# A change to a kernel

A Trainium2 kernel in raw Bass. Each change is traced through the code before it is run; then its result is given, and at the end why.

## The inputs

From the reference program:

~~~python
kernel_name = 'mk_prb_d1_jaxref_r4_4adf6a'
~~~

The reference program's inputs, by name, type and shape:

~~~text
L0_attn_x: float32 [1, 2048, 512]
L0_attn_x_q: float32 [1, 1, 512]
L0_attn_x_k: float32 [1, 1, 512]
L0_attn_x_v: float32 [1, 1, 512]
L0_attn_Wq: float32 [512, 512]
L0_attn_Wk: float32 [512, 512]
L0_attn_Wv: float32 [512, 512]
L0_attn_emb0: float32 [1, 1, 512]
L0_attn_emb1: float32 [1, 1, 512]
L0_ffn_Wr: float32 [64, 512]
L0_ffn_router_bias: float32 [64]
L0_ffn_affinity: float32 [64, 4]
L0_ffn_te_W1: float32 [256, 512]
L0_ffn_te_b1: float32 [256]
L0_ffn_te_W2: float32 [4, 256]
L0_ffn_te_b2: float32 [4]
L0_ffn_Wg: float32 [64, 512, 128]
L0_ffn_Wu: float32 [64, 512, 128]
L0_ffn_Wd: float32 [64, 128, 512]
L0_ffn_Sg: float32 [2, 512, 512]
L0_ffn_Su: float32 [2, 512, 512]
L0_ffn_Sd: float32 [2, 512, 512]
~~~

## The kernel

This version passes the check below. Parts that the changes do not touch are left out, as marked.

~~~python
from contextlib import ExitStack, contextmanager
import concourse.bass as bass
from concourse import mybir
ALU = mybir.AluOpType
# ... lines 5 to 10 stand in the diff
U32 = mybir.dt.uint32
P = 128
N = 2048
D = 512
DC = D // P
NT = N // P
CH = 512
NCH = N // CH
TPC = CH // P
H = 8
DH = D // H
VW = DH + 1
E = 64
K = 4
F = 128
NS = 8
SLOTS = NT * NS
SCORES_FREE, PROBS_FREE, SUMS_FREE, ROWS_FREE = 2, 4, 2, 2
WCOLS = DC * 2 * F + D
EPS = 1e-5
THRESHOLD = 0.001
ND = 4
assert (K * N + E * (P - 1)) // P <= SLOTS <= P
ROW_E0, ROW_E1, ROW_AFF, ROW_RB, ROW_B2 = 0, D, 2 * D, 2 * D + ND * E, 2 * D + ND * E + E
# ... lines 35 to 37 left out
def at_least(eng, sem, value):
    if not (isinstance(value, int) and value <= 0):
        eng.wait_ge(sem, value)
class Own:
    def __init__(self, eng, sem):
        self.eng, self.sem, self.base, self.n = eng, sem, 0, 0
    def mark(self, ins):
        ins.then_inc(self.sem, 1)
        self.n += 1
    def wait(self):
        self.eng.wait_ge(self.sem, self.base + self.n)
    def step(self, ins):
        self.mark(ins)
        self.wait()
    @contextmanager
    def loop(self, trips, per_trip, first=0):
# ... lines 54 to 59 left out
def slot_steps(step, loop):
    for f in range(NS + 1):
        step(0, f, 0)
    with loop(NT - 2) as i:
        for f in range(1, NS + 1):
            step(i * NS, f, i)
    for f in range(1, NS):
# ... lines 67 to 125 stand in the diff
        ident = sb("ident", [P, P])
        iota_e = sb("iota_e", [P, E])
        iota_s = sb("iota_s", [P, P], F16)
        tok_i = sb("tok_i", [P, NT])
        part_i = sb("part_i", [P, 1])
        before = sb("before", [P, P], BF16)
# ... lines 132 to 152 left out
        eid_row = sb("eid_row", [1, SLOTS], I32)
        slotf = sb("slotf", [P, K, NT])
        sloti = sb("sloti", [P, NT, K], U32)
        hii = sb("hii", [P, K, NT], I32)
        hif = sb("hif", [P, K, NT])
        lof = sb("lof", [P, K, NT])
# ... lines 159 to 168 stand in the diff
        dve_own, act_own, pool_own = sem("dve_own"), sem("act_own"), sem("pool_own")
        consts = sem("consts")
        var_eps, rstd_ok, xn_ok, xn_out = sem("var_eps"), sem("rstd_ok"), sem("xn_ok"), sem("xn_out")
        xT_ps, xT_ok, xm_ok = sem("xT_ps"), sem("xT_ok"), sem("xm_ok")
        lg_ps, h1_ps, h1_ok, h1b_ok, z_ps, z_ok, z_exp = (sem(n) for n in (
            "lg_ps", "h1_ps", "h1_ok", "h1b_ok", "z_ps", "z_ok", "z_exp"))
        lg_shift, lg_exp, onehot_ok, rank_ps, count_ps = (sem(n) for n in (
            "lg_shift", "lg_exp", "onehot_ok", "rank_ps", "count_ps"))
        pair_ok, list_ps, eid_ok, eid_ps, idx_ok, eidrow_ok, route_read = (sem(n) for n in (
# ... lines 178 to 193 stand in the diff
        block = ctx.enter_context(nc.Block())
        chunks = list(range(NCH))[::-1]
        units = [(hh, c) for hh in range(2) for c in chunks]
        pairs = [(v, p) for v, (_, c) in enumerate(units) for p in range(2 * (c + 1))]
        NU, NP = len(units), len(pairs)
        first_pair = [min(n for n, (w, _) in enumerate(pairs) if w == v) for v in range(NU)]
        def last_of(v):
            return first_pair[v] + 2 * (units[v][1] + 1)
# ... lines 202 to 204 left out
        def _(sp):
            xv = x.rearrange("(t p) d -> p t d", p=P)
            for g in range(NCH):
                sp.dma_start(xs[:, g * TPC:(g + 1) * TPC, :], xv[:, g * TPC:(g + 1) * TPC, :]).then_inc(x_in[g], 16)
            sp.dma_start(cols_sb[:, :], cols).then_inc(cols_in, 16)
            sp.dma_start(wr_sb, wr).then_inc(wr_in, 16)
            sp.dma_start(te1_sb, te1).then_inc(te_in, 16)
            sp.dma_start(te2_sb[:, :, :], te2).then_inc(te_in, 16)
            for m in range(3):
                sp.dma_start(wq_sb[:, m], wqkv[m]).then_inc(w_in[m], 16)
            sp.dma_start(rows_sb[:, :], rows.to_broadcast([P, ROW_COLS])).then_inc(rows_in, 16)
            xnv = xn_dram.rearrange("(t p) d -> p t d", p=P)
# ... lines 217 to 257 stand in the diff
                sp.dma_start(ov[:, c * TPC:(c + 1) * TPC, :], acc[:, c * TPC:(c + 1) * TPC, :]).then_inc(fin_out, 16)
            sp.wait_ge(fin_out, 16 * NCH)
        @block.gpsimd
        def _(pool):
            own = Own(pool, pool_own)
            own.mark(pool.memset(ident[:, :], 0.0))
            own.mark(pool.memset(ones_b[:, :], 1.0))
            own.mark(pool.memset(before[:, :], 1.0))
# ... lines 266 to 272 stand in the diff
            own.step(pool.iota(part_i[:, :], [[0, 1]], base=0, channel_multiplier=1, allow_small_or_imprecise_dtypes=True))
            own.step(pool.affine_select(out=ident[:, :], in_=ident[:, :], compare_op=ALU.not_equal, fill=1.0, base=0,
                                        pattern=[[-1, P]], channel_multiplier=1))
            pool.affine_select(out=before[:, :], in_=before[:, :], compare_op=ALU.is_gt, fill=0.0, base=0,
                               pattern=[[1, P]], channel_multiplier=-1).then_inc(consts, 1)
            for g in range(NCH):
# ... lines 279 to 282 left out
            for c in range(NCH):
                pool.wait_ge(xT_ok, (c + 1) * TPC)
                if c:
                    pool.wait_ge(mixed[1], c)
# ... lines 287 to 296 left out
            def gather(s, r):
                own.step(pool.tensor_copy(idx_now[:, r:r + 1], idx[:, bass.ds(s, 1)]))
                pool.nop(nofuse=True)
                pool.indirect_dma_start(out=xg[:, r, :], out_offset=None, in_=xn_dram,
                                        in_offset=bass.IndirectOffsetOnAxis(ap=idx_now[:, r:r + 1], axis=0)).then_inc(
                    xg_in[r], 16)
            pool.wait_ge(xn_out, 16 * NCH)
            pool.wait_ge(idx_ok, 1)
# ... lines 305 to 307 left out
            def step(base, f, i):
                s = base + f
                if f and (not isinstance(s, int) or s + 3 < SLOTS):
                    pool.wait_ge(gt_ps, s)
                    gather(s + 3, (f + 3) % 4)
            slot_steps(step, lambda n: own.loop(n, NS, 1))
            pool.wait_ge(y_out[0], 16 * SLOTS // 2)
            pool.wait_ge(y_out[1], 16 * SLOTS // 2)
            pool.wait_ge(sh_ps, SLOTS)
            def gather_rows(m, q):
                pool.wait_ge(combined, m * TPC + (q - 1 + ROWS_FREE))
                own.step(pool.tensor_copy(idx_now[:, q % 2 * K:q % 2 * K + K], sloti[:, bass.ds(m * -TPC + (NT - TPC + q), 1), :].rearrange("p t k -> p (t k)")))
                pool.nop(nofuse=True)
                for k in range(K):
                    pool.indirect_dma_start(
                        out=yrows[:, q % 2, k, :], out_offset=None, in_=y_dram,
                        in_offset=bass.IndirectOffsetOnAxis(ap=idx_now[:, q % 2 * K + k:q % 2 * K + k + 1], axis=0)).then_inc(
                        yrows_in[q % 2], 16)
            with own.loop(H // 2, TPC) as m:
                for v, (hh, c) in enumerate(units):
                    if v % NCH < 2:
                        gather_rows(m, 2 * hh + v % NCH)
                    for q in range(2):
                        n = first_pair[v] + 2 * c + q
                        pool.wait_ge(p_ok, m * NP + (n + 1 + SCORES_FREE))
# ... lines 333 to 340 left out
        def _(act):
            own = Own(act, act_own)
            for t in range(NT):
                act.wait_ge(xT_ps, t + 1)
                act.activation(xnT[:, :, 1 + t * P:1 + (t + 1) * P], psum[:, t % 2, :].rearrange("p (c n) -> p c n", c=DC),
                               ACT.Copy).then_inc(xT_ok, 1)
            act.wait_ge(h1_ps, 1)
            act.wait_ge(cols_in, 16)
            for j in range(2):
                g = act.activation(h1[:, j:j + 1], psum[:, 6, j:j + 1], ACT.Gelu, bias=cols_sb[:, COL_B1 + j:COL_B1 + j + 1],
                                   scale=1.0 / N)
            g.then_inc(h1_ok, 1)
            def values(c):
# ... lines 354 to 399 stand in the diff
                    o = first_column(units[v][1], p)
                    act.wait_ge(s_ps, m * NP + (n + 1))
                    act.wait_ge(pv_ps, m * NP + (n + 1))
                    act.activation(pr[:, n % 4, :, o:CH], psum[:, 2 * (n % 2):2 * (n % 2) + 2, o:CH], ACT.Exp,
                                   scale=4.0).then_inc(p_ok, 1)
        @block.tensor
        def _(pe):
            pe.wait_ge(consts, 1)
            for t in range(NT):
                pe.wait_ge(xn_ok, t + 1)
                at_least(pe, xT_ok, t - 1)
                for d in range(DC):
                    mm = pe.transpose(psum[:, t % 2, d * P:(d + 1) * P], xs[:, t, d * P:(d + 1) * P], ident[:, :])
                mm.then_inc(xT_ps, 1)
            pe.wait_ge(wr_in, 16)
            pe.wait_ge(xT_ok, NT)
            for t in range(NT):
                for d in range(DC):
                    mm = pe.matmul(psum[:, 4 + t // 8, (t % 8) * E:(t % 8 + 1) * E], xnT[:, d, 1 + t * P:1 + (t + 1) * P],
# ... lines 419 to 422 left out
            for j in range(2):
                for d in range(DC):
                    mm = pe.matmul(psum[:, 6, j:j + 1], te1_sb[:, d, j * P:(j + 1) * P], xm[:, 0, d:d + 1],
                                   start=d == 0, stop=d == DC - 1)
            mm.then_inc(h1_ps, 1)
            def project(c):
                for m in range(3):
                    pe.wait_ge(w_in[m], 16)
                    pe.wait_ge(vmixed if m == 2 else mixed[m], c + 1)
                    for n in range(DC):
# ... lines 433 to 440 left out
                        for d in range(DC):
                            if m < 2:
                                mm = pe.matmul(psum[:, u % 4, :], wq_sb[:, m, d, n * P:(n + 1) * P], mix[:, m, d, :],
                                               start=d == 0, stop=d == DC - 1)
                            else:
                                mm = pe.matmul(psum[:, u % 4, :], mix[:, 2, d, n * P:(n + 1) * P], wq_sb[:, 2, d, :],
# ... lines 447 to 450 left out
            for j in range(2):
                mm = pe.matmul(psum[:, 7, 0:ND], h1b[:, j, :], te2_sb[:, j, :], start=j == 0, stop=j == 1)
# ... lines 453 to 455 left out
            for m, w in ((0, before), (1, ones_b)):
                for b in range(2):
                    for k in range(K):
                        mm = pe.matmul(psum[:, 4 + 2 * m + b, :], w[:, :], oh[:, k, b * 8:(b + 1) * 8, :].rearrange("p t e -> p (t e)"),
                                       start=k == 0, stop=k == K - 1)
                mm.then_inc(count_ps if m else rank_ps, 1)
            project(2)
            for n in range(K * NT):
                pe.wait_ge(pair_ok, n + 1)
                mm = pe.matmul(psum[:, 4, 0:P], list_a[:, n % 4, :], list_b[:, n % 4, :], start=n == 0, stop=n == K * NT - 1)
                mm.then_inc(list_ps, 1)
            pe.wait_ge(eid_ok, 1)
            pe.matmul(psum[0:1, 6, 0:P], eid[:, :], ident[:, :], start=True, stop=True).then_inc(eid_ps, 1)
# ... lines 469 to 526 stand in the diff
                    v, p = pairs[n]
# ... lines 528 to 538 stand in the diff
                    v, p = pairs[n]
                    hh, c = units[v]
                    pe.wait_ge(p_ok, m * NP + (n + 1 + SCORES_FREE))
                    if p >= 2 * c:
# ... lines 543 to 545 left out
                    for j in range(2):
                        o = max(2 * p + j - TPC * c, 0) * P
                        mm = pe.matmul(psum[0:VW, 4 + v % 2, o:CH], vst[:, hh, 2 * p + j, :], pr[:, n % 4, j, o:CH],
                                       start=2 * p + j == 0, stop=2 * p + j == TPC * (c + 1) - 1)
                    mm.then_inc(pv_ps, 1)
                def back(v):
                    pe.wait_ge(oT_ok, m * NU + (v + 1 + SUMS_FREE))
                    pe.wait_ge(o_read, m * NU + (v + 1))
                    for t in range(TPC):
                        mm = pe.transpose(psum[:, 6 + v % 2, t * VW:(t + 1) * VW], osb[:, t * P:(t + 1) * P], ident[0:VW, 0:VW])
# ... lines 556 to 566 left out
        def _(dve):
# ... lines 568 to 586 left out
            dve.tensor_tensor(xm[:, 0, :], xm[:, 0, :], xm[:, 1, :], ALU.add).then_inc(xm_ok, 1)
            def shift_mix(m, c):
                dve.wait_ge(xx_ok, c + 1)
                if c:
                    dve.wait_ge(proj_ps, (c - 1) * 3 * DC + (m + 1) * DC)
                for d in range(DC):
                    ins = dve.scalar_tensor_tensor(mix[:, m, d], xx[:, d], cols_sb[:, m * DC + d:m * DC + d + 1],
                                                   xnT[:, d, c * CH + 1:(c + 1) * CH + 1], ALU.mult, ALU.add)
                ins.then_inc(mixed[m], 1)
            def trigger(m, c):
                for n in range(DC):
                    u = c * 3 * DC + m * DC + n
                    dve.wait_ge(proj_ps, u + 1)
                    own.mark(dve.tensor_scalar(low, psum[:, u % 4, :], THRESHOLD, 0.5, ALU.is_gt, ALU.subtract))
# ... lines 601 to 608 stand in the diff
            dve.wait_ge(h1_ok, 1)
            for j in range(2):
                ins = dve.tensor_copy(h1b[:, j, :], h1[:, j:j + 1].to_broadcast([P, P]))
            ins.then_inc(h1b_ok, 1)
# ... lines 613 to 619 left out
            dve.tensor_scalar(td[:, 8:9], td[:, 10:11], -1.0, None, ALU.mult).then_inc(z_ok, 1)
# ... lines 621 to 642 left out
            for k in range(K):
                ins = dve.tensor_tensor(oh[:, k], iota_e[:, :].unsqueeze(1).to_broadcast([P, NT, E]),
# ... lines 645 to 687 left out
            def pair(n):
# ... lines 689 to 691 left out
                dve.tensor_scalar(list_b[:, n % 4, :], iota_s[:, :], hif[:, k, t:t + 1], tok_i[:, t:t + 1],
                                  ALU.is_equal, ALU.mult).then_inc(pair_ok, 1)
# ... lines 694 to 696 left out
            for n in range(K * NT):
                pair(n)
            dve.wait_ge(list_ps, K * NT)
            dve.tensor_copy(idx[:, :], psum[:, 4, 0:P]).then_inc(idx_ok, 1)
            dve.wait_ge(eid_ps, 1)
# ... lines 702 to 744 stand in the diff
            dve.nop(nofuse=True).then_inc(o_read, SUMS_FREE)
            dve.nop(nofuse=True).then_inc(o_ps, 1)
            dve.nop(nofuse=True).then_inc(combined, ROWS_FREE)
            for c in chunks:
                dve.wait_ge(acc_in[c], 16)
            def combine(m, q):
                tile = m * -TPC + (NT - TPC + q)
                dve.wait_ge(yrows_in[q % 2], m * (16 * K * 2) + 16 * K * (q // 2 + 1))
                dst = acc[:, bass.ds(tile, 1), :].rearrange("p a d -> p (a d)")
                for k in range(K):
                    ins = dve.scalar_tensor_tensor(dst, yrows[:, q % 2, k, :], wgt[:, k, bass.ds(tile, 1)], dst, ALU.mult, ALU.add)
                    if k < K - 1:
                        own.step(ins)
                ins.then_inc(combined, 1)
                dve.wait_ge(combined, m * TPC + (q + 1 + ROWS_FREE))
            with own.loop(H // 2, NU * 2 + TPC * (K - 1)) as m:
                for v, (hh, c) in enumerate(units):
# ... lines 762 to 782 stand in the diff
        dve.tensor_scalar(xs[:, t, :], xs[:, t, :], mv[:, t, 0:1], rstd[:, t:t + 1], ALU.subtract, ALU.mult).then_inc(xn_ok, 1)
def kernel(**inputs):
    import numpy as np
    import concourse.bacc as bacc
# ... lines 787 to 819 left out
~~~

## The check

Each version is built for the chip and then run in the instruction-level simulator with its race detector on. The run must end, and the outputs must be finite and agree with the reference within bounds. A version can fail by a data race, a semaphore race, a deadlock, NaN or inf, wrong values, a read of memory that it has not written, or a refusal by the build. The simulator fills memory that was never written with NaN and refuses most reads of bytes that still belong to an earlier tile.

## Change 1, to the kernel above

~~~diff
--- before.py
+++ after.py
@@ -5,6 +5,7 @@
 ACT = mybir.ActivationFunctionType
 AX_X = mybir.AxisListType.X
 F32 = mybir.dt.float32
+F32R = mybir.dt.float32r
 BF16 = mybir.dt.bfloat16
 F16 = mybir.dt.float16
 I32 = mybir.dt.int32
@@ -67,59 +68,17 @@
         step((NT - 1) * NS, f, NT - 1)
 def build(nc, x, wqkv, cols, rows, wr, te1, te2, wshared, wexperts, out):
     with ExitStack() as ctx:
-        def sb(name, shape, dt=F32):
-            return ctx.enter_context(nc.sbuf_tensor(name, shape, dt))
+        def sb(name, shape, dt=F32, phase=ctx):
+            return phase.enter_context(nc.sbuf_tensor(name, shape, dt))
         def sem(name):
             return ctx.enter_context(nc.semaphore(name))
         xn_dram = nc.dram_tensor("xn_dram", [N, D], F32, kind="Internal").ap()
         part_dram = nc.dram_tensor("part_dram", [NT, P, D], F32, kind="Internal").ap()
         y_dram = nc.dram_tensor("y_dram", [SLOTS * P, D], F32, kind="Internal").ap()
+        q_dram = nc.dram_tensor("q_dram", [D, N], BF16, kind="Internal").ap()
+        k_dram = nc.dram_tensor("k_dram", [D, N], BF16, kind="Internal").ap()
+        v_dram = nc.dram_tensor("v_dram", [H, P, NT, VW], F32, kind="Internal").ap()
         y_slots = y_dram.rearrange("(s p) d -> s p d", p=P)
-        reg_a = sb("reg_a", [P, NS * WCOLS])
-        wq_sb = reg_a[:, 0:3 * DC * D].rearrange("p (m c n) -> p m c n", m=3, c=DC)
-        mix = reg_a[:, 3 * DC * D:6 * DC * D].rearrange("p (m c n) -> p m c n", m=3, c=DC)
-        sw = reg_a[:, :].rearrange("p (u n) -> p u n", u=NS)
-        acc = reg_a[:, 0:NT * D].rearrange("p (t d) -> p t d", t=NT)
-        yrows = reg_a[:, NT * D:NT * D + 2 * K * D].rearrange("p (b k d) -> p b k d", b=2, k=K)
-        reg_b = sb("reg_b", [P, NT * D])
-        xs = reg_b[:, :].rearrange("p (t d) -> p t d", t=NT)
-        lg = reg_b[:, 0:1024].rearrange("p (t e) -> p t e", t=NT)
-        lb = reg_b[:, 1024:2048].rearrange("p (t e) -> p t e", t=NT)
-        ex = reg_b[:, 2048:3072].rearrange("p (t e) -> p t e", t=NT)
-        pos = reg_b[:, 3072:4096].rearrange("p (t e) -> p t e", t=NT)
-        prod = reg_b[:, 4096:5120].rearrange("p (t e) -> p t e", t=NT)
-        oh = reg_b[:, 5120:7168].bitcast(BF16).rearrange("p (k t e) -> p k t e", k=K, t=NT)
-        cum = reg_b[:, 7168:8192].rearrange("p (t e) -> p t e", t=NT)
-        ew = reg_b[:, 0:4 * WCOLS].rearrange("p (r n) -> p r n", r=4)
-        xg = reg_b[:, 4 * WCOLS:4 * WCOLS + 4 * D].rearrange("p (r d) -> p r d", r=4)
-        reg_c = sb("reg_c", [P, 4608])
-        xx = reg_c[:, 0:DC * CH].rearrange("p (c n) -> p c n", c=DC)
-        low = reg_c[:, 2048:2304].bitcast(BF16)
-        high = reg_c[:, 2304:2560].bitcast(BF16)
-        te1_sb = reg_c[:, 2560:3584].rearrange("p (c n) -> p c n", c=DC)
-        wr_sb = reg_c[:, 3584:3840].rearrange("p (c n) -> p c n", c=DC)
-        h1b = reg_c[:, 3840:4096].rearrange("p (j n) -> p j n", j=2)
-        list_a = reg_c[:, 4096:4352].bitcast(F16).rearrange("p (r n) -> p r n", r=4)
-        list_b = reg_c[:, 4352:4608].bitcast(F16).rearrange("p (r n) -> p r n", r=4)
-        xgT = reg_c[:, 0:1024].rearrange("p (b c n) -> p b c n", b=2, c=DC)
-        xst = reg_c[:, 1024:1536].rearrange("p (c n) -> p c n", c=DC)
-        sg = reg_c[:, 1536:1792].rearrange("p (u n) -> p u n", u=2)
-        hb = reg_c[:, 1792:2048].rearrange("p (u n) -> p u n", u=2)
-        hT = reg_c[:, 2048:2304].rearrange("p (u n) -> p u n", u=2)
-        ysb = reg_c[:, 2304:3328].rearrange("p (b n) -> p b n", b=2)
-        psh = reg_c[:, 3328:3840]
-        xt = reg_c[:, 3840:4352]
-        pr = reg_c[:, 0:4096].rearrange("p (r j n) -> p r j n", r=4, j=2)
-        xo = reg_c[:, 4096:4352].rearrange("p (t d) -> p t d", t=TPC)
-        rden = reg_c[:, 4352:4356]
-        XW = N + 8
-        xnT_t = sb("xnT", [P, DC * XW])
-        xnT = xnT_t[:, :].rearrange("p (c n) -> p c n", c=DC)
-        keys = xnT_t[:, 0:N].bitcast(BF16).rearrange("p (h n) -> p h n", h=2)
-        vst = xnT_t[:, N:N + 2 * NT * VW].rearrange("p (h t v) -> p h t v", h=2, t=NT)
-        osb = xnT_t[0:VW, N + 2 * NT * VW:N + 2 * NT * VW + CH]
-        bits = [sb("qbits", [P, DC, N], BF16), sb("kbits", [P, DC, N], BF16)]
-        vals = sb("vals", [P, NT, H * VW])
         rows_sb = sb("rows_sb", [P, ROW_COLS])
         cols_sb = sb("cols_sb", [P, COL_COLS])
         te2_sb = sb("te2_sb", [P, 2, ND])
@@ -159,10 +118,64 @@
         idx = sb("idx", [P, SLOTS], U32)
         idx_now = sb("idx_now", [P, 2 * K], U32)
         psum = ctx.enter_context(nc.psum_tensor("psum", [P, 8, CH], F32))
+        with ExitStack() as front:
+            reg_b = sb("reg_b", [P, NT * D], phase=front)
+            reg_c = sb("reg_c", [P, 4608], phase=front)
+            XW = N + 8
+            xnT = sb("xnT", [P, DC, XW], phase=front)
+            reg_a = sb("reg_a", [P, 6 * DC * D], phase=front)
+            bits = [sb("qbits", [P, DC, N], BF16, front), sb("kbits", [P, DC, N], BF16, front)]
+            vals = sb("vals", [P, H, NT, VW], phase=front)
+        wq_sb = reg_a[:, 0:3 * DC * D].rearrange("p (m c n) -> p m c n", m=3, c=DC)
+        mix = reg_a[:, 3 * DC * D:6 * DC * D].rearrange("p (m c n) -> p m c n", m=3, c=DC)
+        xs = reg_b[:, :].rearrange("p (t d) -> p t d", t=NT)
+        lg = reg_b[:, 0:1024].rearrange("p (t e) -> p t e", t=NT)
+        lb = reg_b[:, 1024:2048].rearrange("p (t e) -> p t e", t=NT)
+        ex = reg_b[:, 2048:3072].rearrange("p (t e) -> p t e", t=NT)
+        pos = reg_b[:, 3072:4096].rearrange("p (t e) -> p t e", t=NT)
+        prod = reg_b[:, 4096:5120].rearrange("p (t e) -> p t e", t=NT)
+        oh = reg_b[:, 5120:7168].bitcast(BF16).rearrange("p (k t e) -> p k t e", k=K, t=NT)
+        cum = reg_b[:, 7168:8192].rearrange("p (t e) -> p t e", t=NT)
+        xx = reg_c[:, 0:DC * CH].rearrange("p (c n) -> p c n", c=DC)
+        te1_sb = reg_c[:, 2560:3584].rearrange("p (c n) -> p c n", c=DC)
+        wr_sb = reg_c[:, 3584:3840].rearrange("p (c n) -> p c n", c=DC)
+        h1b = reg_c[:, 3840:4096].rearrange("p (j n) -> p j n", j=2)
+        list_a = reg_c[:, 2048:2304].bitcast(F16).rearrange("p (r n) -> p r n", r=4)
+        list_b = reg_c[:, 2304:2560].bitcast(F16).rearrange("p (r n) -> p r n", r=4)
+        low, high = reg_c[:, 4096:4352].bitcast(BF16), reg_c[:, 4352:4608].bitcast(BF16)
+        with ExitStack() as middle:
+            sraw = sb("sraw", [P, 2 * WCOLS + 16], phase=middle)
+            eraw = sb("eraw", [P, 4, WCOLS], phase=middle)
+            xg = sb("xg", [P, 4, D], phase=middle)
+            ew_r = [sb(f"ew_r{b}", [P, 2, WCOLS], F32R, middle) for b in range(2)]
+            xT_r = sb("xT_r", [P, 2, 2, DC, P], F32R, middle)
+            xst_r = sb("xst_r", [P, 2, DC, P], F32R, middle)
+            xtile = sb("xtile", [P, D], phase=middle)
+            h_r = sb("h_r", [P, 2, 2, P], F32R, middle)
+            hb = sb("hb", [P, 2, F], phase=middle)
+            sg = sb("sg", [P, 2, F], phase=middle)
+            ysb = sb("ysb", [P, 2, D], phase=middle)
+            psh = sb("psh", [P, D], phase=middle)
+            xt = sb("xt", [P, D], phase=middle)
+            sw_r = sb("sw_r", [P, NS, 2, WCOLS], F32R, middle)
+        with ExitStack() as end:
+            keys = sb("keys", [DH, 2, N], BF16, end)
+            queries = sb("queries", [DH, 2, N], BF16, end)
+            vst = sb("vst", [P, 2, NT, VW], phase=end)
+            osb_t = sb("osb", [VW, CH], phase=end)
+            xo = sb("xo", [P, TPC, DH], phase=end)
+            rden = sb("rden", [P, TPC], phase=end)
+            pr = sb("pr", [P, 4, 2, CH], phase=end)
+            acc = sb("acc", [P, NT, D], phase=end)
+            yrows = sb("yrows", [P, 2, K, D], phase=end)
+        osb = osb_t[:, :]
         def gate_up(w, c):
             return w[:, c * 2 * F:(c + 1) * 2 * F]
         def down(w):
             return w[:, DC * 2 * F:WCOLS]
+        UP, DOWN, ALL = slice(0, DC * 2 * F), slice(DC * 2 * F, WCOLS), slice(0, WCOLS)
+        def as_f32(ap):
+            return ap.bitcast(F32)
         x_in = [sem(f"x_in{g}") for g in range(NCH)]
         rows_in, cols_in, te_in, wr_in = sem("rows_in"), sem("cols_in"), sem("te_in"), sem("wr_in")
         w_in = [sem(f"w_in{m}") for m in range(3)]
@@ -178,16 +191,21 @@
             "pair_ok", "list_ps", "eid_ok", "eid_ps", "idx_ok", "eidrow_ok", "route_read"))
         xx_ok, mixed, vmixed = sem("xx_ok"), [sem("mixed_q"), sem("mixed_k")], sem("vmixed")
         proj_ps, bits_read, v_read = sem("proj_ps"), sem("bits_read"), sem("v_read")
-        sw_in = [sem(f"sw_in{f}") for f in range(NS)]
+        sw_in = [sem(f"sw_in{b}") for b in range(2)]
         ew_in = [sem(f"ew_in{r}") for r in range(4)]
         xg_in = [sem(f"xg_in{r}") for r in range(4)]
-        gt_ps, xgT_ok, stage_ok = sem("gt_ps"), sem("xgT_ok"), sem("stage_ok")
-        gu_ps, silu_ok, h_ok, hT_ps, hT_ok = ([sem(f"{n}_moe"), sem(f"{n}_shared")] for n in (
-            "gu_ps", "silu_ok", "h_ok", "hT_ps", "hT_ok"))
+        bits_ok, bits_out, v_out = sem("bits_ok"), sem("bits_out"), sem("v_out")
+        xtile_in, st_ps, gt_ps = sem("xtile_in"), sem("st_ps"), sem("gt_ps")
+        x_high, x_low, st_high, st_low = sem("x_high"), sem("x_low"), sem("st_high"), sem("st_low")
+        eup_high, eup_low, edn_high, edn_low = sem("eup_high"), sem("eup_low"), sem("edn_high"), sem("edn_low")
+        sw_high, sw_low = sem("sw_high"), sem("sw_low")
+        gu_ps, silu_ok, h_ok, hT_ps, hT_high, hT_low = ([sem(f"{n}_moe"), sem(f"{n}_shared")] for n in (
+            "gu_ps", "silu_ok", "h_ok", "hT_ps", "hT_high", "hT_low"))
         y_ps, y_ok, y_out = sem("y_ps"), sem("y_ok"), [sem("y_out0"), sem("y_out1")]
         sh_ps, part_ok, part_out, xt_in = sem("sh_ps"), sem("part_ok"), sem("part_out"), sem("xt_in")
         sh_read = sem("sh_read")
-        staged, acc_in, combined = sem("staged"), [sem(f"acc_in{c}") for c in range(NCH)], sem("combined")
+        head_in = [sem("head_in0"), sem("head_in1")]
+        acc_in, combined = [sem(f"acc_in{c}") for c in range(NCH)], sem("combined")
         yrows_in = [sem("yrows_in0"), sem("yrows_in1")]
         s_ps, p_ok, masked, pv_ps, oT_ok, o_ps, o_read, unit_ok, fin_out = (sem(n) for n in (
             "s_ps", "p_ok", "masked", "pv_ps", "oT_ok", "o_ps", "o_read", "unit_ok", "fin_out"))
@@ -217,41 +235,82 @@
             for g in range(NCH):
                 sp.wait_ge(xn_ok, (g + 1) * TPC)
                 sp.dma_start(xnv[:, g * TPC:(g + 1) * TPC, :], xs[:, g * TPC:(g + 1) * TPC, :]).then_inc(xn_out, 16)
-            def load_expert(s, slot_in_ring):
+            def load_expert(s, r):
                 e = sp.value_load(eid_row[0:1, bass.ds(s, 1)], min_val=0, max_val=E - 1)
-                sp.dma_start(ew[:, slot_in_ring, :], wexperts[bass.ds(e, 1)].rearrange("a p n -> p (a n)")).then_inc(
-                    ew_in[slot_in_ring], 16)
+                sp.dma_start(eraw[:, r, :], wexperts[bass.ds(e, 1)].rearrange("a p n -> p (a n)")).then_inc(ew_in[r], 16)
+            def load_shared(u):
+                sp.dma_start(sraw[:, u % 2 * WCOLS:(u % 2 + 1) * WCOLS], wshared[u]).then_inc(sw_in[u % 2], 16)
+            def store_chunk(c):
+                t = slice(c * CH, (c + 1) * CH)
+                sp.wait_ge(bits_ok, (c + 1) * 2 * DC)
+                for m, d in ((0, q_dram), (1, k_dram)):
+                    sp.dma_start(d.rearrange("(c p) n -> p c n", p=P)[:, :, t], bits[m][:, :, t]).then_inc(bits_out, 16)
+                sp.wait_ge(v_read, (c + 1) * TPC)
+                sp.wait_ge(consts, 1)
+                sp.dma_start(v_dram.rearrange("h p t v -> p h t v")[:, :, c * TPC:(c + 1) * TPC],
+                             vals[:, :, c * TPC:(c + 1) * TPC]).then_inc(v_out, 16)
+            for c in range(NCH - 1):
+                store_chunk(c)
             sp.wait_ge(eidrow_ok, 1)
             sp.wait_ge(route_read, 1)
+            sp.wait_ge(vmixed, NCH)
             for s in range(4):
                 load_expert(s, s)
+            for u in range(2):
+                load_shared(u)
+            sp.dma_start(xtile[:, :], xn_dram[0:P, :]).then_inc(xtile_in, 16)
+            store_chunk(NCH - 1)
             sp.wait_ge(proj_ps, NCH * 3 * DC)
-            for f in range(NS):
-                sp.dma_start(sw[:, f, :], wshared[f]).then_inc(sw_in[f], 16)
-            sp.dma_start(xt, x[0:P, :]).then_inc(xt_in, 16)
+            sp.dma_start(xt[:, :], x[0:P, :]).then_inc(xt_in, 16)
             def step(base, f, i):
                 s = base + f
                 if f == 0:
                     return
+                if isinstance(s, int) and s < NS - 1:
+                    sp.wait_ge(sw_low, s + 1)
+                    load_shared(s + 1)
                 sp.wait_ge(y_ok, s)
                 sp.dma_start(y_slots[bass.ds(s - 1, 1)].rearrange("a p d -> p (a d)"), ysb[:, (f - 1) % 2, :]).then_inc(
                     y_out[(f - 1) % 2], 16)
                 if not isinstance(s, int) or s + 3 < SLOTS:
+                    sp.wait_ge(edn_low, s)
                     load_expert(s + 3, (f + 3) % 4)
+                if f == 2 and not (isinstance(i, int) and i == NT - 1):
+                    sp.wait_ge(st_ps, i + 1)
+                    sp.dma_start(xtile[:, :], xn_dram[bass.ds((i + 1) * P, P), :]).then_inc(xtile_in, 16)
                 if f == NS:
                     sp.wait_ge(part_ok, i + 1)
-                    sp.dma_start(part_dram[bass.ds(i, 1)].rearrange("a p d -> p (a d)"), psh).then_inc(part_out, 16)
-                    sp.dma_start(xt, x[bass.ds((i + 1) * P, P), :]).then_inc(xt_in, 16)
+                    sp.dma_start(part_dram[bass.ds(i, 1)].rearrange("a p d -> p (a d)"), psh[:, :]).then_inc(part_out, 16)
+                    sp.dma_start(xt[:, :], x[bass.ds((i + 1) * P, P), :]).then_inc(xt_in, 16)
             slot_steps(step, lambda n: sp.Fori(1, 1 + n))
+            sp.wait_ge(edn_low, SLOTS)
+            sp.wait_ge(eup_low, SLOTS)
+            sp.wait_ge(bits_out, 16 * 2 * NCH)
+            sp.wait_ge(v_out, 16 * NCH)
+            def load_head(m, hh):
+                h = m * 2 + hh
+                for dst, d in ((queries, q_dram), (keys, k_dram)):
+                    sp.dma_start(dst[:, hh, :], d.rearrange("(h r) n -> h r n", r=DH)[bass.ds(h, 1)].rearrange(
+                        "a r n -> r (a n)")).then_inc(head_in[hh], 16)
+                sp.dma_start(vst[:, hh].rearrange("p t v -> p (t v)"), v_dram[bass.ds(h, 1)].rearrange(
+                    "a p t v -> p (a t v)")).then_inc(head_in[hh], 16)
+            load_head(0, 0)
+            load_head(0, 1)
             sp.wait_ge(y_ok, SLOTS)
             sp.dma_start(y_slots[SLOTS - 1], ysb[:, (SLOTS - 1) % 2, :]).then_inc(y_out[(SLOTS - 1) % 2], 16)
             sp.wait_ge(part_ok, NT)
-            sp.dma_start(part_dram[NT - 1], psh).then_inc(part_out, 16)
+            sp.dma_start(part_dram[NT - 1], psh[:, :]).then_inc(part_out, 16)
             sp.wait_ge(part_out, 16 * NT)
+            sp.wait_ge(y_out[0], 16 * SLOTS // 2)
+            sp.wait_ge(y_out[1], 16 * SLOTS // 2)
             sp.wait_ge(sh_ps, SLOTS)
             for c in chunks:
                 sp.dma_start(acc[:, c * TPC:(c + 1) * TPC, :],
                              part_dram[c * TPC:(c + 1) * TPC].rearrange("t p d -> p t d")).then_inc(acc_in[c], 16)
+            with sp.Fori(0, H // 2 - 1) as m:
+                for hh in range(2):
+                    sp.wait_ge(pv_ps, m * NP + (last_of(NCH * hh + NCH - 1) + PROBS_FREE))
+                    load_head(m + 1, hh)
             ov = out.rearrange("(t p) d -> p t d", p=P)
             for n, c in enumerate(chunks):
                 sp.wait_ge(unit_ok, (H // 2) * NU - NCH + n + 1)
@@ -266,7 +325,7 @@
             own.mark(pool.memset(mhalf[:, :], -0.5))
             own.mark(pool.memset(xnT[:, :, 0:1], 0.0))
             own.mark(pool.memset(ones_e[:, :], 1.0))
-            own.mark(pool.memset(vals[:, :, :].rearrange("p t (h v) -> p (t h) v", h=H)[:, :, DH:VW], 1.0))
+            own.mark(pool.memset(vals[:, :, :, :].rearrange("p h t v -> p (h t) v")[:, :, DH:VW], 1.0))
             own.mark(pool.iota(iota_e[:, :], [[1, E]], base=0, channel_multiplier=0, allow_small_or_imprecise_dtypes=True))
             own.mark(pool.iota(iota_s[:, :], [[1, P]], base=0, channel_multiplier=0, allow_small_or_imprecise_dtypes=True))
             own.mark(pool.iota(tok_i[:, :], [[P, NT]], base=0, channel_multiplier=1, allow_small_or_imprecise_dtypes=True))
@@ -354,46 +413,81 @@
                 for t in range(TPC):
                     u = c * 3 * DC + 2 * DC + t
                     act.wait_ge(proj_ps, u + 1)
-                    act.activation(vals[:, c * TPC + t, :].rearrange("p (h v) -> p h v", h=H)[:, :, 0:DH],
+                    act.activation(vals[:, :, c * TPC + t, 0:DH],
                                    psum[:, u % 4, :].rearrange("p (h v) -> p h v", h=H), ACT.Sigmoid).then_inc(v_read, 1)
             values(0)
             act.wait_ge(z_ok, 1)
             act.activation(td[:, 4:8], td[:, 0:4], ACT.Exp, bias=td[:, 8:9], accum_out=td[:, 9:10]).then_inc(z_exp, 1)
             act.wait_ge(lg_shift, 1)
             act.activation(ex, ex, ACT.Exp).then_inc(lg_exp, 1)
-            for c in range(1, NCH):
+            for c in range(1, NCH - 1):
                 values(c)
-            def tokens(s, f):
+            def expert_high(s, f, cols, done, used):
+                act.wait_ge(ew_in[f % 4], 16 * (s // 4 + 1) if isinstance(s, int) else (s - f % 4) * 4 + 16)
+                at_least(act, used, s - 1)
+                act.activation(ew_r[f % 2][:, 0, cols], eraw[:, f % 4, cols], ACT.Copy).then_inc(done, 1)
+            def shared_high(u):
+                act.wait_ge(sw_in[u % 2], 16 * (u // 2 + 1))
+                if u == 2:
+                    act.wait_ge(bits_out, 16 * 2 * NCH)
+                    act.wait_ge(v_out, 16 * NCH)
+                act.activation(sw_r[:, u, 0], sraw[:, u % 2 * WCOLS:(u % 2 + 1) * WCOLS], ACT.Copy).then_inc(sw_high, 1)
+            def tokens_high(s, f):
                 act.wait_ge(gt_ps, s + 1)
                 at_least(act, gu_ps[0], s - 1)
-                act.activation(xgT[:, f % 2], psum[:, 0, :].rearrange("p (c n) -> p c n", c=DC), ACT.Copy).then_inc(xgT_ok, 1)
-            def stage(i):
-                act.activation(xst, xnT[:, :, bass.ds(i * P + 1, P)], ACT.Copy).then_inc(stage_ok, 1)
+                act.activation(xT_r[:, f % 2, 0], psum[:, 0, :].rearrange("p (c n) -> p c n", c=DC), ACT.Copy).then_inc(x_high, 1)
+            def tile_high(i):
+                act.wait_ge(st_ps, i + 1)
+                act.activation(xst_r[:, 0], psum[:, 0, :].rearrange("p (c n) -> p c n", c=DC), ACT.Copy).then_inc(st_high, 1)
             def silu(kind, s):
                 act.wait_ge(gu_ps[kind], s + 1)
                 at_least(act, h_ok[kind], s)
                 act.activation(sg[:, kind], psum[:, 1 + kind, 0:F], ACT.Silu).then_inc(silu_ok[kind], 1)
+            def hidden_high(kind, s):
+                act.wait_ge(hT_ps[kind], s + 1)
+                at_least(act, y_ps if kind == 0 else sh_ps, s)
+                act.activation(h_r[:, kind, 0], psum[:, 3 + kind, 0:P], ACT.Copy).then_inc(hT_high[kind], 1)
             def rows_out(y, f):
                 act.wait_ge(y_ps, y + 1)
                 at_least(act, y_out[f % 2], 16 * (y // 2) if isinstance(y, int) else (y - f % 2) * 8)
                 act.activation(ysb[:, f % 2], psum[:, 5 + f % 2, :], ACT.Copy).then_inc(y_ok, 1)
-            stage(0)
-            tokens(0, 0)
+            act.wait_ge(bits_ok, NCH * 2 * DC)
+            act.wait_ge(idx_ok, 1)
+            act.wait_ge(mixed[1], NCH)
+            act.wait_ge(vmixed, NCH)
+            expert_high(0, 0, UP, eup_high, gu_ps[0])
+            expert_high(0, 0, DOWN, edn_high, y_ps)
+            values(NCH - 1)
+            act.wait_ge(proj_ps, NCH * 3 * DC)
+            shared_high(0)
+            tile_high(0)
+            tokens_high(0, 0)
             def step(base, f, i):
                 s = base + f
+                more = not isinstance(s, int) or s + 1 < SLOTS
+                if more:
+                    expert_high(s + 1, f + 1, UP, eup_high, gu_ps[0])
                 silu(0, s)
                 if f:
+                    hidden_high(1, s - 1)
+                if more:
+                    tokens_high(s + 1, f + 1)
+                if f:
                     rows_out(s - 1, f - 1)
-                if not isinstance(s, int) or s + 1 < SLOTS:
-                    tokens(s + 1, f + 1)
+                if more:
+                    expert_high(s + 1, f + 1, DOWN, edn_high, y_ps)
+                if isinstance(s, int) and s + 1 < NS:
+                    shared_high(s + 1)
                 silu(1, s)
-                if f == NS - 1 and not (isinstance(i, int) and i == NT - 1):
-                    stage(i + 1)
+                hidden_high(0, s)
+                if f == NS - 1 and more:
+                    tile_high(i + 1)
             slot_steps(step, lambda n: act.Fori(1, 1 + n))
+            hidden_high(1, SLOTS - 1)
             rows_out(SLOTS - 1, SLOTS - 1)
-            act.wait_ge(y_out[0], 16 * SLOTS // 2)
-            act.wait_ge(y_out[1], 16 * SLOTS // 2)
-            act.wait_ge(part_out, 16 * NT)
+            act.wait_ge(edn_low, SLOTS)
+            act.wait_ge(eup_low, SLOTS)
+            act.wait_ge(gt_ps, SLOTS)
             act.nop(nofuse=True).then_inc(p_ok, SCORES_FREE)
             with act.Fori(0, H // 2) as m:
                 for n, (v, p) in enumerate(pairs):
@@ -469,58 +563,81 @@
             project(3)
             def transpose_tokens(s, f):
                 pe.wait_ge(xg_in[f % 4], 16 * (s // 4 + 1) if isinstance(s, int) else (s - f % 4) * 4 + 16)
-                at_least(pe, xgT_ok, s)
+                at_least(pe, x_low, s)
                 for d in range(DC):
                     mm = pe.transpose(psum[:, 0, d * P:(d + 1) * P], xg[:, f % 4, d * P:(d + 1) * P], ident[:, :])
                 mm.then_inc(gt_ps, 1)
+            def transpose_tile(i, slots):
+                pe.wait_ge(xtile_in, i * 16 + 16)
+                at_least(pe, x_low, slots)
+                for d in range(DC):
+                    mm = pe.transpose(psum[:, 0, d * P:(d + 1) * P], xtile[:, d * P:(d + 1) * P], ident[:, :])
+                mm.then_inc(st_ps, 1)
+            def in_parts(dst, lhs, rhs, first, last):
+                for n, (a, b) in enumerate(((1, 0), (0, 1), (0, 0))):
+                    mm = pe.matmul(dst, lhs[a], rhs[b], start=first and n == 0, stop=last and n == 2)
+                return mm
             def up(kind, s, lhs, w):
                 at_least(pe, h_ok[kind], s)
                 for d in range(DC):
-                    mm = pe.matmul(psum[:, 1 + kind, 0:2 * F], lhs[:, d, :], gate_up(w, d), start=d == 0, stop=d == DC - 1)
+                    mm = in_parts(psum[:, 1 + kind, 0:2 * F], [lhs[:, a, d, :] for a in range(2)],
+                                  [gate_up(w[:, b], d) for b in range(2)], d == 0, d == DC - 1)
                 mm.then_inc(gu_ps[kind], 1)
             def transpose_hidden(kind, s):
                 pe.wait_ge(h_ok[kind], s + 1)
-                at_least(pe, hT_ok[kind], s)
+                at_least(pe, hT_low[kind], s)
                 pe.transpose(psum[:, 3 + kind, 0:P], hb[:, kind, :], ident[:, :]).then_inc(hT_ps[kind], 1)
             def down_expert(y, f):
-                pe.wait_ge(hT_ok[0], y + 1)
+                pe.wait_ge(edn_low, y + 1)
+                pe.wait_ge(hT_low[0], y + 1)
                 at_least(pe, y_ok, y - 1)
-                pe.matmul(psum[:, 5 + f % 2, :], hT[:, 0, :], down(ew[:, f % 4]), start=True, stop=True).then_inc(y_ps, 1)
+                w = ew_r[f % 2]
+                in_parts(psum[:, 5 + f % 2, :], [h_r[:, 0, a, :] for a in range(2)], [down(w[:, b]) for b in range(2)],
+                         True, True).then_inc(y_ps, 1)
             def down_shared(y, f, tile):
-                pe.wait_ge(hT_ok[1], y + 1)
+                pe.wait_ge(hT_low[1], y + 1)
                 u = f % NS
                 if u == 0:
                     at_least(pe, sh_read, tile)
-                pe.matmul(psum[:, 7, :], hT[:, 1, :], down(sw[:, u]), start=u == 0, stop=u == NS - 1).then_inc(sh_ps, 1)
+                in_parts(psum[:, 7, :], [h_r[:, 1, a, :] for a in range(2)], [down(sw_r[:, u, b]) for b in range(2)],
+                         u == 0, u == NS - 1).then_inc(sh_ps, 1)
             pe.wait_ge(idx_ok, 1)
             pe.wait_ge(eidrow_ok, 1)
             pe.wait_ge(bits_read, NCH * 2 * DC)
             pe.wait_ge(v_read, NT)
+            transpose_tile(0, 0)
+            pe.wait_ge(st_low, 1)
             transpose_tokens(0, 0)
             def step(base, f, i):
                 s = base + f
-                pe.wait_ge(xgT_ok, s + 1)
-                pe.wait_ge(ew_in[f % 4], 16 * (s // 4 + 1) if isinstance(s, int) else (s - f % 4) * 4 + 16)
-                up(0, s, xgT[:, f % 2], ew[:, f % 4])
+                pe.wait_ge(x_low, s + 1)
+                pe.wait_ge(eup_low, s + 1)
+                up(0, s, xT_r[:, f % 2], ew_r[f % 2])
                 if f:
                     down_expert(s - 1, f - 1)
                     transpose_hidden(1, s - 1)
-                if not isinstance(s, int) or s + 1 < SLOTS:
-                    transpose_tokens(s + 1, f + 1)
                 u = f % NS
                 tile = i if f < NS else i + 1
                 if u == 0:
-                    pe.wait_ge(stage_ok, tile + 1)
-                pe.wait_ge(sw_in[u], 16)
-                up(1, s, xst, sw[:, u])
+                    pe.wait_ge(st_low, tile + 1)
+                if not isinstance(s, int) or s + 1 < SLOTS:
+                    transpose_tokens(s + 1, f + 1)
+                if isinstance(s, int) and s < NS:
+                    pe.wait_ge(sw_low, s + 1)
+                up(1, s, xst_r, sw_r[:, u])
                 if f:
                     down_shared(s - 1, f - 1, i)
                 transpose_hidden(0, s)
+                if f == NS - 1 and (not isinstance(s, int) or s + 1 < SLOTS):
+                    transpose_tile(i + 1, s + 2)
             slot_steps(step, lambda n: pe.Fori(1, 1 + n))
             down_expert(SLOTS - 1, SLOTS - 1)
             transpose_hidden(1, SLOTS - 1)
             down_shared(SLOTS - 1, SLOTS - 1, NT - 1)
-            pe.wait_ge(xgT_ok, SLOTS)
+            pe.wait_ge(x_low, SLOTS)
+            pe.wait_ge(h_ok[0], SLOTS)
+            pe.wait_ge(h_ok[1], SLOTS)
+            pe.wait_ge(hT_low[0], SLOTS)
             pe.nop(nofuse=True).then_inc(pv_ps, PROBS_FREE)
             with pe.Fori(0, H // 2) as m:
                 def scores(n):
@@ -528,11 +645,11 @@
                     hh, c = units[v]
                     o = first_column(c, p)
                     if n == first_pair[v] and v % NCH == 0:
-                        pe.wait_ge(staged, m * 2 + (hh + 1))
+                        pe.wait_ge(head_in[hh], m * 48 + 48)
                     pe.wait_ge(p_ok, m * NP + (n + 1))
                     for j in range(2):
                         mm = pe.matmul(psum[:, 2 * (n % 2) + j, o:CH], keys[:, hh, (2 * p + j) * P:(2 * p + j + 1) * P],
-                                       bits[0][:, :, c * CH + o:(c + 1) * CH][:, bass.ds(m, 1), :].rearrange("p a n -> p (a n)"),
+                                       queries[:, hh, c * CH + o:(c + 1) * CH],
                                        start=True, stop=True)
                     mm.then_inc(s_ps, 1)
                 def weighted(n):
@@ -601,8 +718,9 @@
                     dve.tensor_scalar(high, psum[:, u % 4, :], -THRESHOLD, 0.5, ALU.is_ge, ALU.subtract).then_inc(bits_read, 1)
                     dve.wait_ge(bits_read, c * 2 * DC + m * DC + n + 1)
                     own.wait()
-                    own.step(dve.tensor_tensor_scan(bits[m][:, n, c * CH:(c + 1) * CH], high, low,
-                                                    bits[m][:, n, c * CH - 1:c * CH] if c else -0.5, ALU.min, ALU.max))
+                    dve.tensor_tensor_scan(bits[m][:, n, c * CH:(c + 1) * CH], high, low,
+                                           bits[m][:, n, c * CH - 1:c * CH] if c else -0.5, ALU.min, ALU.max).then_inc(bits_ok, 1)
+                    dve.wait_ge(bits_ok, c * 2 * DC + m * DC + n + 1)
             dve.wait_ge(cols_in, 16)
             shift_mix(0, 0)
             shift_mix(1, 0)
@@ -702,43 +820,64 @@
             dve.tensor_copy(eid_row[:, :], psum[0:1, 6, 0:P]).then_inc(eidrow_ok, 1)
             for m in range(2):
                 trigger(m, 3)
+            def expert_low(s, f, cols, high, done):
+                dve.wait_ge(high, s + 1)
+                dve.tensor_tensor(ew_r[f % 2][:, 1, cols], eraw[:, f % 4, cols], as_f32(ew_r[f % 2][:, 0, cols]),
+                                  ALU.subtract).then_inc(done, 1)
+            def shared_low(u):
+                dve.wait_ge(sw_high, u + 1)
+                dve.tensor_tensor(sw_r[:, u, 1], sraw[:, u % 2 * WCOLS:(u % 2 + 1) * WCOLS], as_f32(sw_r[:, u, 0]),
+                                  ALU.subtract).then_inc(sw_low, 1)
+            def tokens_low(s, f):
+                dve.wait_ge(x_high, s + 1)
+                dve.tensor_tensor(xT_r[:, f % 2, 1], psum[:, 0, :].rearrange("p (c n) -> p c n", c=DC),
+                                  as_f32(xT_r[:, f % 2, 0]), ALU.subtract).then_inc(x_low, 1)
+            def tile_low(i):
+                dve.wait_ge(st_high, i + 1)
+                dve.tensor_tensor(xst_r[:, 1], psum[:, 0, :].rearrange("p (c n) -> p c n", c=DC), as_f32(xst_r[:, 0]),
+                                  ALU.subtract).then_inc(st_low, 1)
             def hidden(kind, s):
                 dve.wait_ge(silu_ok[kind], s + 1)
                 at_least(dve, hT_ps[kind], s)
                 dve.tensor_tensor(hb[:, kind], psum[:, 1 + kind, F:2 * F], sg[:, kind], ALU.mult).then_inc(h_ok[kind], 1)
-            def hidden_T(kind, s):
-                dve.wait_ge(hT_ps[kind], s + 1)
-                at_least(dve, y_ps if kind == 0 else sh_ps, s)
-                dve.tensor_copy(hT[:, kind], psum[:, 3 + kind, 0:P]).then_inc(hT_ok[kind], 1)
+            def hidden_low(kind, s):
+                dve.wait_ge(hT_high[kind], s + 1)
+                dve.tensor_tensor(h_r[:, kind, 1], psum[:, 3 + kind, 0:P], as_f32(h_r[:, kind, 0]),
+                                  ALU.subtract).then_inc(hT_low[kind], 1)
             def shared_out(i):
                 dve.wait_ge(sh_ps, (i + 1) * NS)
                 dve.wait_ge(xt_in, 16 * (i + 1))
                 at_least(dve, part_out, 16 * i)
-                dve.tensor_tensor(psh, psum[:, 7, :], xt, ALU.add).then_inc(sh_read, 1)
+                dve.tensor_tensor(psh[:, :], psum[:, 7, :], xt[:, :], ALU.add).then_inc(sh_read, 1)
                 dve.wait_ge(sh_read, i + 1)
-                dve.tensor_tensor(psh, psh, rows_sb[:, ROW_E0:ROW_E0 + D], ALU.add).then_inc(part_ok, 1)
+                dve.tensor_tensor(psh[:, :], psh[:, :], rows_sb[:, ROW_E0:ROW_E0 + D], ALU.add).then_inc(part_ok, 1)
+            expert_low(0, 0, UP, eup_high, eup_low)
+            expert_low(0, 0, DOWN, edn_high, edn_low)
+            shared_low(0)
+            tile_low(0)
+            tokens_low(0, 0)
             def step(base, f, i):
                 s = base + f
+                more = not isinstance(s, int) or s + 1 < SLOTS
+                if more:
+                    expert_low(s + 1, f + 1, UP, eup_high, eup_low)
                 hidden(0, s)
                 if f:
-                    hidden_T(1, s - 1)
+                    hidden_low(1, s - 1)
+                if more:
+                    tokens_low(s + 1, f + 1)
+                    expert_low(s + 1, f + 1, DOWN, edn_high, edn_low)
+                if isinstance(s, int) and s + 1 < NS:
+                    shared_low(s + 1)
                 hidden(1, s)
                 if f == NS:
                     shared_out(i)
-                hidden_T(0, s)
+                hidden_low(0, s)
+                if f == NS - 1 and more:
+                    tile_low(i + 1)
             slot_steps(step, lambda n: dve.Fori(1, 1 + n))
-            hidden_T(1, SLOTS - 1)
+            hidden_low(1, SLOTS - 1)
             shared_out(NT - 1)
-            dve.wait_ge(gu_ps[1], SLOTS)
-            dve.wait_ge(stage_ok, NT)
-            for hh in range(2):
-                dve.memset(keys[DH - DH * hh:2 * DH - DH * hh, hh, :].bitcast(U32), 0)
-            def stage(m, hh):
-                rows_ = slice(DH * hh, DH * hh + DH)
-                dve.tensor_copy(keys[rows_, hh, :], bits[1][rows_, bass.ds(m, 1), :].rearrange("p a n -> p (a n)"))
-                dve.tensor_copy(vst[:, hh], vals[:, :, bass.ds(m * (2 * VW) + hh * VW, VW)]).then_inc(staged, 1)
-            stage(0, 0)
-            stage(0, 1)
             own.step(dve.tensor_tensor(rows_sb[:, ROW_E1:ROW_E1 + D], rows_sb[:, ROW_E1:ROW_E1 + D],
                                        rows_sb[:, ROW_E0:ROW_E0 + D], ALU.subtract))
             dve.nop(nofuse=True).then_inc(oT_ok, SUMS_FREE)
@@ -762,21 +901,19 @@
                     dve.wait_ge(pv_ps, m * NP + (last_of(v) + PROBS_FREE))
                     dve.wait_ge(o_ps, m * NU + (v + 1))
                     dve.tensor_copy(osb, psum[0:VW, 4 + v % 2, :]).then_inc(oT_ok, 1)
-                    if v % NCH == NCH - 1:
-                        stage((m + 1) % (H // 2), hh)
                     if v % NCH in (1, 2):
                         dve.wait_ge(unit_ok, m * NU + v)
                         combine(m, 2 * hh + v % NCH - 1)
                     dve.wait_ge(o_ps, m * NU + (v + 2))
                     o = psum[:, 6 + v % 2, 0:TPC * VW].rearrange("p (t v) -> p t v", v=VW)
-                    own.step(dve.reciprocal(rden, o[:, :, DH]))
-                    dve.tensor_tensor(xo, o[:, :, 0:DH], rden.unsqueeze(2).to_broadcast([P, TPC, DH]), ALU.mult).then_inc(o_read, 1)
+                    own.step(dve.reciprocal(rden[:, :], o[:, :, DH]))
+                    dve.tensor_tensor(xo[:, :, :], o[:, :, 0:DH], rden[:, :].unsqueeze(2).to_broadcast([P, TPC, DH]), ALU.mult).then_inc(o_read, 1)
                     dve.wait_ge(o_read, m * NU + (v + 1 + SUMS_FREE))
                     own.step(dve.tensor_tensor(
-                        xo, xo, rows_sb[:, bass.ds(m * (2 * DH) + (ROW_E1 + hh * DH), DH)].unsqueeze(1).to_broadcast([P, TPC, DH]),
+                        xo[:, :, :], xo[:, :, :], rows_sb[:, bass.ds(m * (2 * DH) + (ROW_E1 + hh * DH), DH)].unsqueeze(1).to_broadcast([P, TPC, DH]),
                         ALU.mult))
                     dst = acc[:, c * TPC:(c + 1) * TPC, bass.ds(m * (2 * DH) + hh * DH, DH)]
-                    dve.tensor_tensor(dst, dst, xo, ALU.add).then_inc(unit_ok, 1)
+                    dve.tensor_tensor(dst, dst, xo[:, :, :], ALU.add).then_inc(unit_ok, 1)
 def normalise(dve, g, rstd_ok, xn_ok, xs, mv, rstd):
     dve.wait_ge(rstd_ok, g + 1)
     for t in range(g * TPC, (g + 1) * TPC):
~~~

### Trace

1. Hunks in order.
- F32R is added. `sb` gains `phase`. `q_dram`, `k_dram`, `v_dram` appear and the region views go.
- Three stacks, `front`, `middle`, `end`, each open and close in turn, so they reuse one address range.
- Semaphores: `bits_ok`, `bits_out`, `v_out`, the high/low pairs, `xtile_in`, `st_ps`, `head_in` are added. `staged`, `xgT_ok`, `stage_ok` go.
- SP: chunk stores, `load_shared`, `xtile`, `load_head`, and changed waits before `acc`.
- Pool: only the `vals` memset view.
- ACT: high halves. Before attention, its `y_out` and `part_out` waits become `edn_low`, `eup_low`, `gt_ps`.
- PE: `transpose_tile`, three-part matmuls, keys/queries of 64 partitions.
- DVE: `bits_ok`, low halves, no `stage`.

2. Space, in bytes per partition from the common base.
- Front: reg_b 32768, reg_c 18432, xnT 32896, reg_a 49152, bits 32768, vals 33280; sum 199296. The removed buffers are the same sizes (NS*WCOLS*4 = 49152), so the peak is unchanged.
- Middle: sraw 0-12352, eraw to 36928, xg to 45120, ew_r to 69696, xT_r to 77888, xst_r to 81984, xtile to 84032, h_r to 86080, hb to 87104, sg to 88128, ysb to 92224, psh to 94272, xt to 96320, sw_r to 194624. This is below front.
- End: keys to 8192, queries to 16384, vst to 24704, osb to 26752, xo to 27776, rden to 27792 (27808 with its padding), pr to 44192, acc to 76960, yrows to 93344. Space closes.

3. Front to middle. Do the first middle writes meet live front bytes?
- eraw and sraw cover reg_b and the start of `xx`. SP waits `eidrow_ok`, `route_read` and `vmixed` NCH.
- ew_r0 covers `low`/`high` (49152-51200). ACT waits `bits_ok` 32, whose last scan reads them.
- xg covers list_a/list_b. Pool waits `idx_ok`, which follows `list_ps` 64.
- The last `shift_mix` calls stand in omitted lines; they must precede `trigger(m, 3)`.
- h_r, hb, sg, ysb and sw_r 0 to 2 lie on reg_a. ACT waits `proj_ps` 48 first.
- sw_r 3 begins at 133184 and reaches qbits at 133248. `shared_high(2)` has already waited `bits_out` 128 and `v_out` 64. The printed part closes.

4. Chunk stores. bits_ok grows 8 per chunk, in the order `c*2*DC + m*DC + n`, and SP waits `(c+1)*8`. `v_read` grows 4 per chunk. For chunk 3, ACT waits `bits_ok` 32 before `values(3)`. Does PE need `values(3)` for that? The q and k units 36-43 need banks whose earlier reads belong to chunk 2 and to `bits_read`, so PE reaches them. SP issues experts 0-3 before `store_chunk(3)`, so `expert_high(0)` gets its data. No cycle.

5. Slot loop waits, s = 0, 1, 60 and 127.
- At s = 0 PE needs `x_low` 1 and `eup_low` 1, both from the DVE prelude, fed by ACT's prelude and `transpose_tile(0, 0)`.
- At s = 1, `shared_high(2)` needs u = 2; SP loads it after `sw_low` 2, incremented in DVE step 0.
- At s = 60, `expert_high(61)` waits `ew_in[1]` at (61-1)*4+16 = 256, the 16th load of ring slot 1, issued in SP step 58 after `edn_low` 58. It also waits `gu_ps[0]` 60, slot 59's use of the same ew_r half.
- At f = 7, `transpose_tile(i+1, s+2)` waits for the low read of slot s+1 out of bank 0. At f = 8 PE waits `st_low` before the next token transpose.
- At s = 127, `more` is false and no extra tile is asked for. The loop closes.

6. PSUM. Bank 0 is read by ACT, then by DVE after `x_high` or `st_high`, and PE rewrites after the low count. Banks 3 and 4 go through `hT_high`, `hT_low`. Banks 1 and 2 wait `h_ok`. Each `tensor_tensor` has one PSUM input at most, which is what the Trainium skill's PSUM page allows. Matmul widths are 256 and 512 columns into one bank. About float32r matmul operands the Trainium skill says that matmul loads fp32/fp32r weights itself; nothing printed makes them illegal.

7. Head data. q_dram rows are `(c p)`, so head h is rows 64h to 64h+63 and lands on partitions 0-63 of both operands. SP waits `bits_out` 128 and `v_out` 64 before reading back, and each head posts three DMAs, matching `m * 48 + 48`. Reloads wait `pv_ps` for the last unit of that half. Correct.

8. Middle to end. keys, queries and vst lie on sraw and eraw, and SP waits `edn_low` and `eup_low` 128. pr lies on eraw and xg, and ACT waits `edn_low`, `eup_low` and `gt_ps` 128. acc lies on xg's tail, ew_r and xT_r; SP waits `y_ok`, `sh_ps` and all stores. These close.

9. yrows runs 76960-93344, written by Pool's gathers. The overlap is 92224-93344, the tail of `yrows[:, 1, 3, :]` (91296-93344). Padding rden to 32 bytes, counted here, moves this by 16 only. Who still reads psh? SP's `sp.dma_start(part_dram[NT - 1], psh[:, :]).then_inc(part_out, 16)`. Is its completion known to Pool before the gather with q = 1?

10. Pool's waits before that gather: `y_out[0]`, `y_out[1]`, `sh_ps` SLOTS, then `combined` at 0 + (1 - 1 + 2) = 2.
- The nop `then_inc(combined, ROWS_FREE)` supplies both counts. It follows `shared_out(NT - 1)`, which produces psh but waits only `part_out` 240, the previous stores. DVE's `acc_in` waits stand after the nop.
- `y_out[1]` covers the store issued just before psh's. The Trainium skill's DMA page says two DMAs on one queue are not ordered in completion, and the gather comes from another queue besides.

11. Does attention supply an order? Between q = 0 and q = 1 Pool waits `p_ok` 9 and 10, eight exps of unit 0. Those need `s_ps`, `pv_ps` (4 free) and `head_in[0]` 48. The head loads are issued before psh's store and do not wait for it. ACT formerly had `act.wait_ge(part_out, 16 * NT)` before releasing `p_ok`; the diff removes it, and the PE waits that replace the old ones name no `part_out`. `oT_ok` is freed by a DVE nop before `acc_in`. Only SP waits `part_out` 256, and it passes that on through `acc_in` to DVE's combines, which Pool meets first for later gathers. Pool lines 333-340, mask work after the `p_ok` wait, are left out; nothing printed there touches `part_out`.

12. Weighing. The read of psh by the last partial store and the write of `yrows[:, 1, 3, :]` by the first q = 1 gather share 1120 bytes on each partition, with no wait between them on any printed path. In time the store would usually finish long before, so values may stay right, but a detector that follows ordering should report it. The other overlaps checked close on printed waits, apart from the unseen `shift_mix` position. The forecast is a data race at psh and yrows.

Verdict before the run: it fails with a data race (chance of passing: 22 in 100).

### Result

The version failed with a data race.

~~~text
RaceCondition: Single-core race (core 0)
WRITE(yrows) without proper synchronization with prior op READ(psh) that updates part_out to 256, but this WRITE only waited on part_out >= 240. Both are SDMA packets (numbered per (queue, engine) ring, over the whole run, in the order their producers registered them): prior is packets on HWDGE queue of SP (qSPDynamicHW) engines 0,1,2,3,4,5,6,7,8,9,10,11,12,13,14,15 (#345 on engine 0); current is packets on SWDGE queue 0 (qPoolDynamic) engines 0,1,2,3,4,5,6,7,8,9,10,11,12,13,14,15 (#135 on engine 0): different DMA queues, and nothing but a waited semaphore orders packets across queues. Remedy: [cut]
Prior Instruction I-648 :  SP DMACopy wait:S[part_ok]>=16 out=[dt.float32@part_dram_set+983040:[[512, 128], [1, 512]]] in=[dt.float32@psh_set:[[512, 128], [1, 512]]] queue=qSPDynamicHW mode=Copy oob_is_err=True cce_op=AluOpType.bypass single_packet=False ant_dge_precooked=True  update:S[part_out]+=16
Current Instruction I-1110 :  PL DMACopy out=[dt.float32@yrows_set+3584:[[4096, 128], [1, 512]]] in=[dt.float32@y_dram_set:[[512, 16384], [1, 512]], dt.uint32@idx_now_set+7:[[8, 128], [1, 1]], R[Pool_last_index_1108]] queue=qPoolDynamic mode=Copy oob_is_err=True cce_op=AluOpType.bypass single_packet=False ant_dge_precooked=False  update:S[yrows_in1]+=16
Prior Instruction Traceback:
  File
~~~

## Trying a fix

Steps 9 to 12 found this fault. The prior is SP's store I-648 of `psh`, which takes `part_out` to 256; the current is Pool's gather I-1110 into `yrows` at element 3584, q = 1 and k = 3, known only to follow 240. Pool needs the missing count of 16 before `gather_rows`.

~~~diff
--- before.py
+++ after.py
@@ -374,4 +374,5 @@
             pool.wait_ge(y_out[1], 16 * SLOTS // 2)
             pool.wait_ge(sh_ps, SLOTS)
+            pool.wait_ge(part_out, 16 * NT)
             def gather_rows(m, q):
                 pool.wait_ge(combined, m * TPC + (q - 1 + ROWS_FREE))
~~~

The wait for `part_out` 256 orders SP's last read of `psh` before every gather into `yrows`. That store depends on `part_ok` 16 from DVE and on SP, neither of which needs Pool's attention work, so no cycle arises. Sizes and increments stay unchanged. Other bytes under `yrows` have their readers covered by `y_out` and `sh_ps`. The remaining risk is a later fault in head reloads or values, which the race hid; their printed counts agree. Chance of passing: 86 in 100.

The patched version passed the check.

The run confirms that this one wait removes the reported race and that the check finds no second fault behind it; the patched version was not run on a chip. It cures the fault. It also holds the q = 0 gathers, whose `yrows` half shares no byte with `psh`, so their overlap with the last store is given up. A wait on `part_out` in DVE before its `combined` nop would be another place.

## Why change 1 failed

The rule, from the Trainium skill's DMA page, is that the ordering a kernel author has between DMAs is the completion semaphore; here no wait for the last `part_out` count stood between these two, which are on different queues. A chip therefore has the same unordered read and write; how often it would corrupt the last tile is not run. The old kernel kept `psh` in `reg_c` and `yrows` in `reg_a`, so they never overlapped. Its `act.wait_ge(part_out, 16 * NT)` guarded `pr`, which did lie on `psh`.

The trace in hindsight. The forecast before the first run was right, and by the reported cause. Steps 9 and 10 decided it, and their arithmetic recounts.

Step 3 puts all of h_r on reg_a, but its first 64 bytes, 84032-84096, lie on the end of xnT; the passing run shows no fault from that.

Step 3 left the place of the last `shift_mix` calls open, and step 11 did not have the omitted Pool lines. The patched version, which differs by one wait, shows no fault from the first. The message confirms that the omitted Pool lines gave no order. Step 6's doubt about float32r operands is settled for the build and simulator alone.

To carry over. When fixed regions become stacked phases that share addresses, recompute which old buffers each new one covers, and order every write of the new one after the last reads and writes of the old ones on those bytes, by DMAs and engines alike. A direct wait or a chain of waits can do this; count what every semaphore in the chain really implies.
